# A change to a kernel

A Trainium2 kernel in raw Bass. Each change is traced through the code before it is run; then its result is given, and at the end why.

## The inputs

From the reference program:

~~~python
kernel_name = 'mk_metaformer_d1_conv_nhwc512_r4_04e763'
~~~

The reference program's inputs, by name, type and shape:

~~~text
x: float32 [4, 32, 49, 128]
L0_conv_Wq: float32 [128, 128]
L0_conv_Wk: float32 [128, 128]
L0_conv_Wv: float32 [128, 128]
L0_conv_Wp: float32 [128, 128]
L0_conv_bp: float32 [128]
L0_conv_wq: float32 []
L0_conv_wk: float32 []
L0_conv_wv: float32 []
L0_conv_wa: float32 []
L0_conv_wp: float32 []
L0_ffn_Wg: float32 [128, 8]
L0_ffn_W1: float32 [8, 128, 512]
L0_ffn_b1: float32 [8, 512]
L0_ffn_W2: float32 [8, 512, 128]
L0_ffn_b2: float32 [8, 128]
~~~

## The kernel

This version passes the check below. Parts that the changes do not touch are left out, as marked.

~~~python
from contextlib import ExitStack
import concourse.bass as bass
from concourse import mybir
ALU = mybir.AluOpType
ACT = mybir.ActivationFunctionType
AX = mybir.AxisListType
F32 = mybir.dt.float32
BF16 = mybir.dt.bfloat16
F32R = mybir.dt.float32r
I32 = mybir.dt.int32
F16 = mybir.dt.float16
class Steps:
    def __init__(self, engine, semaphore):
        self.engine, self.semaphore, self.base, self.count = engine, semaphore, 0, 0
    def mark(self, instruction):
        instruction.then_inc(self.semaphore, 1)
        self.count += 1
        return self.count
    def wait(self, mark):
        self.engine.wait_ge(self.semaphore, self.base + mark)
def metaformer_block(nc, x, Wq, Wk, Wv, Wp, bp, lif_w, Wg, W1, b1, W2, b2, out):
    T, B, N, C = x.shape
    TB = T * B
    E, _, HID = W1.shape
    HB = HID // 128
    HEADS = 8
    D = C // HEADS
    NPAD = 64
    PAIRS = TB // 2
    LN1_EPS, LN2_EPS, GATE_EPS = 1e-6, 1e-5, 1e-6
    TOK = TB * N
    TILES = TOK // 128
    R = 7
    G = TILES // R
# ... lines 35 to 41 stand in the diff
    W = R * 128
    GATE_CUTS = [0, 7, 15, 23, 30, 36, 39, 42, 45, TILES]
    GR = max(b - a for a, b in zip(GATE_CUTS, GATE_CUTS[1:]))
# ... lines 45 to 51 stand in the diff
    HALVES = ROWS // 128
    CAP = TOK + ROWS
    PIECES = 2 * TOK // ROWS + E - 1
    PIECES += -PIECES % 4
    PAYLOAD = C + 2
# ... lines 57 to 65 left out
    GATES = len(GATED)
# ... lines 67 to 75 left out
    def norm2_block(g):
        return (128 * GATED[g][1] - 1) // BC
    norm1_slot = {g: max(W * g // BC - 2, 0) if g else -1 for g in range(G)}
    norm2_slot = {g: norm2_block(g) + LAG + 1 for g in range(GATES)}
# ... lines 80 to 83 left out
    def norms(slot):
        return ([(0, g) for g in range(G) if norm1_slot[g] == slot]
                + [(1, g) for g in range(GATES) if norm2_slot[g] == slot])
# ... lines 87 to 95 stand in the diff
                early = turns + early
            else:
                late += turns
        return early, late
# ... lines 100 to 102 left out
    norm_rank = {x: i for i, x in enumerate(norm_order)}
    item_rank, ring = {}, {}
    for s in range(-1, END):
        ring[s] = ring_items(s)
        for it in ring[s][0] + ring[s][1]:
            item_rank[it] = len(item_rank)
    ctx = ExitStack()
    with ctx:
        def sb(name, shape, dt=F32):
            return ctx.enter_context(nc.sbuf_tensor(name, shape, dt))
        def sem(name):
            return ctx.enter_context(nc.semaphore(name))
        PS = ctx.enter_context(nc.psum_tensor("PS", [128, 8, 512], F32))
        RING, KVT_BANK, KV_BANK, Y_BANK, GATE_BANK, OUT_BANK = 0, 2, 3, 5, 6, 7
# ... lines 117 to 128 stand in the diff
        y_turned = [sb(f"y_turned{i}", [128, 1, YROWS], F16) for i in range(2)]
        HY = [sb(f"HY{i}", [128, BC]) for i in range(2)]
        VY = sb("VY", [128, BT, BC])
        ysp = [sb(f"ysp{i}", [128, BC], BF16) for i in range(2)]
        no_rows = sb("no_rows", [BLOCKS, (YROWS - BC) * C], F16)
        osp = sb("osp", [128, TOK], BF16)
        mask = sb("mask", [128, HEADS, D])
        identf = sb("identf", [128, 128])
# ... lines 137 to 143 stand in the diff
        bsg = sb("bsg", [128, 1])
# ... lines 145 to 150 stand in the diff
        Wg_s = sb("Wg_s", [128, E])
        W2_s = sb("W2_s", [128, E, HB, C])
        b1r = sb("b1r", [E * HB, 128])
        b1c = sb("b1c", [128, E * HB])
        b2b = sb("b2b", [128, E, C])
        rank = sb("rank", [128, E])
        score = sb("score", [128, TILES, 2])
        XG = [sb(f"XG{i}", [128, GR, PAYLOAD]) for i in range(SENDING)]
# ... lines 159 to 169 left out
        before = sb("before", [128, 128], BF16)
# ... lines 171 to 182 left out
        region_end = sb("region_end", [128, E], I32)
        rows_in = [sb(f"rows_in{i}", [128, HALVES, PAYLOAD]) for i in range(DEEP)]
        target = [sb(f"target{i}", [128, HALVES], I32) for i in range(DEEP)]
# ... lines 186 to 192 stand in the diff
        passed = spare[:, 0:2 * PIECES * E].rearrange("p (k j e) -> p k j e", k=2, e=E)
        tally = spare[:, 2 * PIECES * E:2 * PIECES * E + E * COUNTS].rearrange("p (e m) -> p e m", e=E)
        W1_s = H_all[:].rearrange("p i w s n -> p (i w s n)")[:, 0:E * HID].rearrange("p (e h) -> p e h", e=E)
        y_rows = nc.dram_tensor("y_rows", (BLOCKS * YROWS, C), F16, kind="Internal").ap()
        shares = ([xT[:, i * 2 * W:(i + 1) * 2 * W] for i in range(3)]
                  + [W1_s.rearrange("p e h -> p (e h)")[:, i * 2 * W:(i + 1) * 2 * W] for i in range(2)]
                  + [W2_s[:].rearrange("p e b c -> p (e b c)")[:, i * 2 * W:(i + 1) * 2 * W] for i in range(2)])
        shares = [a.rearrange("p (n k c) -> p n k c", k=2, c=C) for a in shares]
        by_expert = nc.dram_tensor("by_expert", (E * CAP + ROWS, PAYLOAD), F32, kind="Internal").ap()
        by_token = nc.dram_tensor("by_token", (2 * TOK, C), F32, kind="Internal").ap()
# ... lines 203 to 214 left out
        w_ready = sem("w_ready")
# ... lines 216 to 220 left out
        token_ready = sem("token_ready")
        xn_ready = sem("xn_ready")
        xt_turned = sem("xt_turned")
# ... lines 224 to 229 stand in the diff
        kv_masked = sem("kv_masked")
        y_done = sem("y_done")
        y_copied = sem("y_copied")
# ... lines 233 to 238 left out
        osp_ready = sem("osp_ready")
# ... lines 240 to 273 left out
        def _(sp):
            load_x = lambda g: sp.dma_start(X[:, R * g:R * g + R, :], x_v[:, R * g:R * g + R, :])
            load_x(0).then_inc(x_in[0], 16)
            sp.wait_ge(w_in, 16 * 7)
            for g in range(1, G):
                load_x(g).then_inc(x_in[g], 16)
            sp.dma_start(W2_s[:], W2.rearrange("e (b h) c -> h e b c", h=128)).then_inc(ffn_in, 16)
            sp.dma_start(b1r[:], b1.rearrange("e (b h) -> (e b) h", h=128)).then_inc(ffn_in, 16)
            sp.dma_start(b2b[:], b2.rearrange("e c -> (e c)").partition_broadcast(128)
                         .rearrange("p (e c) -> p e c", c=C)).then_inc(ffn_in, 16)
            sp.wait_ge(no_rows_set, 1)
            with nc.allow_non_contiguous_dma(reason="the rows between two blocks"):
# ... lines 286 to 291 stand in the diff
                with nc.allow_non_contiguous_dma(reason="a channel's tokens of one image"):
                    sp.dma_start(block[0:BC, :].rearrange("r c -> (r c)").rearrange("(b c n) -> c b n", b=SB, n=N),
                                 y_cols[i % 2][:]).then_inc(y_out[i % 2], 16)
                sp.wait_ge(y_out[i % 2], 16 * (i // 2 + 1))
                if i >= 2:
# ... lines 297 to 304 stand in the diff
            for e in range(E // 2):
                end = sp.value_load(region_end[0:1, e:e + 1], min_val=e * CAP, max_val=e * CAP + TOK)
                sp.dma_start(by_expert[bass.ds(end, ROWS), :].rearrange("(p a) c -> p a c", a=HALVES),
                             pad_src).then_inc(padded, 16)
            sp.wait_ge(pieces_ready, 1)
            sp.wait_ge(padded, 16 * (E + 1))
            for i in range(SENDING):
                last = max(g for g in range(GATES) if g % SENDING == i)
                sp.wait_ge(scattered[i], sent_until(last + SENDING))
            for j in range(PIECES):
                start = sp.value_load(piece_start[0:1, j:j + 1], min_val=0, max_val=E * CAP)
                sp.wait_ge(piece_read, j + 1)
                sp.dma_start(rows_in[j % DEEP][:], by_expert[bass.ds(start, ROWS), :]
                             .rearrange("(p a) c -> p a c", a=HALVES)).then_inc(piece_in[j % DEEP], 16)
            for b in range(DEEP):
                sp.wait_ge(rows_sent[b], 16 * HALVES * (PIECES // DEEP))
            sp.wait_ge(down_done, PIECES + AHEAD)
            for g in range(G):
                sp.dma_start(shares[g], by_token_v[:, R * g:R * g + R]).then_inc(shares_in[g], 16)
            for g in range(G):
                sp.wait_ge(out_ready, g + 1)
                sp.dma_start(out_v[:, R * g:R * g + R, :], X[:, R * g:R * g + R, :]).then_inc(stored, 16)
            sp.wait_ge(stored, 16 * G)
        @block.gpsimd
        def _(pool):
            steps = Steps(pool, pools)
            steps.mark(pool.memset(ones[:], 1.0))
            steps.mark(pool.memset(spikes[0][:, :, :, N:NPAD], 0.0))
            steps.mark(pool.memset(spikes[1][:, :, :, N:NPAD], 0.0))
            pool.memset(no_rows[:], 0.0).then_inc(no_rows_set, 1)
            steps.wait(3)
# ... lines 336 to 338 left out
            pool.affine_select(out=identb[:], in_=one, compare_op=ALU.is_equal, fill=0.0, base=0,
# ... lines 340 to 344 left out
            steps.wait(m)
# ... lines 346 to 350 left out
            pool.affine_select(out=before[:], in_=one, compare_op=ALU.is_ge, fill=0.0, base=-1,
                               pattern=[[1, 128]], channel_multiplier=-1).then_inc(consts, 1)
            pool.affine_select(out=upto[:], in_=ones[:, 0:E * E].rearrange("p (e f) -> p e f", f=E),
                               compare_op=ALU.is_ge, fill=0.0, base=0, pattern=[[1, E], [-1, E]],
# ... lines 355 to 360 left out
            m = steps.mark(pool.memset(pad_rows[:], 0.0))
            steps.wait(m)
            pool.memset(pad_rows[:, :, C:C + 1], SKIPPED).then_inc(consts, 1)
# ... lines 364 to 377 left out
            for j in range(PIECES):
# ... lines 379 to 381 left out
                pool.sem_inc(rows_taken, 1)
                for a in range(HALVES):
                    pool.indirect_dma_start(by_token, bass.IndirectOffsetOnAxis(
                        ap=target[b][:, a:a + 1], axis=0), rows_out[b][:, a, :], None,
                        bounds_check=last_row, oob_is_err=False).then_inc(rows_sent[b], 16)
        NCONST = 13
# ... lines 388 to 394 stand in the diff
                act.dma_start(Wg_s[:], Wg).then_inc(w_in, 16)
            act.wait_ge(w_in, 16 * 7)
            nc.scalar.activation(sg[:], lw[:], ACT.Exp, scale=-1.0).then_inc(lw_exp, 1)
            def spread(phase, g):
                act.wait_ge(var_ready, norm_rank[phase, g] + 1)
                cols = slice(*tiles(phase, g))
                nc.scalar.activation(ln[:, phase, 4, cols], ln[:, phase, 3, cols], ACT.Sqrt,
                                     bias=(lneps1, lneps2)[phase][:], scale=1.0 / C).then_inc(std_ready, 1)
            def normalise(phase, g):
# ... lines 404 to 406 left out
                elif g >= SENDING:
# ... lines 408 to 410 left out
                for n in range(k0, k1):
                    dst = XG[g % SENDING][:, n - k0, 0:C] if phase else XN[:, n - k0, :]
                    m = nc.scalar.activation(dst, X[:, n, :], ACT.Identity, scale=ln[:, phase, 5, n:n + 1],
                                             bias=ln[:, phase, 1, n:n + 1])
                m.then_inc(xn_ready, 1)
            def copy_item(item):
                kind, w, b, c = item
                n = item_rank[item]
                act.wait_ge(ring_done, n + 1)
                bank = PS[:, RING + n % 2, :]
                if kind == "turn":
                    k0, k1 = turn_cuts(w, b)[c]
# ... lines 423 to 443 stand in the diff
                    act.wait_ge(consts, NCONST)
                act.wait_ge(kv_done, i + 1)
                if i >= 2:
                    act.wait_ge(y_done, i - 1)
                for head in range(HEADS):
                    cols = slice(head * D, head * D + D)
                    src = PS[:, KV_BANK:KV_BANK + 2, :].rearrange("p h (i c) -> p h i c", i=4)[:, :, :, cols]
                    dst = KV[i % 2][:].rearrange("p i h c -> p h i c")[:, :, :, cols]
                    m = nc.scalar.activation(dst, src, ACT.Copy, scale=mask[:, head, 0:1])
                m.then_inc(kv_masked, 1)
            def copy_y(i):
                act.wait_ge(y_done, i + 1)
                if i >= 2:
                    act.wait_ge(y_out[i % 2], 16 * (i // 2))
                nc.scalar.activation(y_cols[i % 2][:].rearrange("p b n -> p (b n)"), PS[:, Y_BANK, 0:BC],
                                     ACT.Copy, scale=D ** -0.5).then_inc(y_copied, 1)
            def gate_exponents():
                act.wait_ge(gate_in, GATES)
                nc.scalar.activation(below[:], below[:], ACT.Exp).then_inc(gate_exp, 1)
                nc.scalar.activation(below2[:, 1], below2[:, 0], ACT.Exp).then_inc(gate_exp, 1)
            for slot in range(-1, END):
# ... lines 465 to 473 stand in the diff
                    copy_item(it)
                if 1 <= slot <= BLOCKS:
# ... lines 476 to 481 left out
                if 1 <= slot <= BLOCKS:
# ... lines 483 to 498 left out
            def gelu(j, b):
                e = expert_on_act(j)
                act.wait_ge(down_done, j + 1)
                for hb in range(HB):
                    act.wait_ge(up_done, HB * (j + AHEAD) + hb + 1)
                    nc.scalar.activation(hid[b][:, hb, :], PS[:, hb, 0:ROWS], ACT.Gelu,
                                         bias=b1c[:, bass.ds(e * HB + hb, 1)]).then_inc(gelu_done, 1)
            def set_w2(j, b):
                e = expert_on_act(j)
                act.wait_ge(down_done, j + 1)
                nc.scalar.activation(w2_now[b],
                                     W2_s[:].rearrange("p e b c -> p (e b c)")[:, bass.ds(e * HB * C, HB * C)],
                                     ACT.Copy).then_inc(w2_set, 1)
# ... lines 512 to 518 left out
            for g in range(G):
                act.wait_ge(shares_in[g], 16)
                for r in range(R):
                    n = R * g + r
                    m = nc.scalar.activation(shares[g][:, r, 1, :], shares[g][:, r, 1, :], ACT.Copy,
                                             scale=score[:, n, 1:2])
                m.then_inc(second_weighed, 1)
        @block.vector
        def _(v):
            steps = Steps(v, dve)
            do = steps.mark
            do(v.memset(lneps1[:], LN1_EPS))
            do(v.memset(lneps2[:], LN2_EPS))
            def chain(ins):
                steps.wait(do(ins))
            norm_mark = {}
            def norm_stats(phase, g, stage):
# ... lines 536 to 538 left out
                if stage == 0:
                    steps.wait(row_stats_step[0])
# ... lines 541 to 545 left out
                elif stage == 3:
                    steps.wait(norm_mark["gap"])
                    norm_mark["gap"] = do(v.tensor_tensor(l[:, 1, :], l[:, 1, :], l[:, 1, :], ALU.mult))
                elif stage == 4:
                    steps.wait(norm_mark["sum"])
                    norm_mark["mean"] = do(v.tensor_scalar(l[:, 0, :], l[:, 0, :], 0.5, None, ALU.mult))
                elif stage == 5:
                    steps.wait(max(norm_mark["gap"], norm_mark["squares"]))
                    v.scalar_tensor_tensor(l[:, 3, :], l[:, 1, :], C / 4.0, l[:, 2, :], ALU.mult,
                                           ALU.add).then_inc(var_ready, 1)
            row_stats_step = [0]
            def row_stats(rows):
                for k in rows:
                    row_stats_step[0] = do(v.bn_stats(stats[:, k, :], X[:, k, :]))
            def norm_stage(slot, point):
                for phase, g in norms(slot):
                    k0, k1 = tiles(phase, g)
                    if point == RESIDUAL_AT:
                        if phase:
                            add_residual(g)
                        else:
                            v.wait_ge(x_in[g], 16)
                    if STATS_AT <= point < NORM_AT:
                        share = -(-(k1 - k0) // (NORM_AT - STATS_AT))
                        first = k0 + share * (point - STATS_AT)
                        row_stats(range(min(first, k1), min(first + share, k1)))
                    norm_stats(phase, g, point - NORM_AT)
                    norm_spread(phase, g, point - SPREAD_AT)
            def spike_y(i, stage):
                state = VY[:, i % BT, :]
                first, last = i < BT, i >= BLOCKS - BT
                y = y_turned[i % 2][:, 0, 0:BC]
                potential = y if first else HY[i % 2][:]
                if stage == 0:
                    v.wait_ge(y_back[i % 2], 16 * (i // 2 + 1))
                    if not first:
# ... lines 582 to 588 stand in the diff
                    m.then_inc(ysp_ready, 1)
                    if last:
                        v.wait_ge(ysp_ready, i + 1)
                        v.sem_inc(hy_used, 1)
                elif not last:
                    v.scalar_tensor_tensor(state, potential, y_fires[:], potential, ALU.is_lt, ALU.mult
                                           ).then_inc(hy_used, 1)
            y_step = [0]
            def norm_spread(phase, g, stage):
# ... lines 598 to 602 left out
                elif stage == 1:
                    v.wait_ge(rstd_ready, norm_rank[phase, g] + 1)
                    if (phase, g) in ON_SCALAR:
                        v.scalar_tensor_tensor(l[:, 1, :], l[:, 0, :], -1.0, l[:, 5, :], ALU.mult,
                                               ALU.mult).then_inc(shift_ready, 1)
                elif stage == 2 and phase:
                    if g >= SENDING:
                        v.wait_ge(scattered[g % SENDING], sent_until(g))
                    v.tensor_copy(XG[g % SENDING][:, 0:k1 - k0, C], twice_token[:, k0:k1]).then_inc(token_ready, 1)
            def add_residual(g):
# ... lines 613 to 616 left out
                v.tensor_tensor(rows, PS[:, OUT_BANK, :].bitcast(BF16)[:, 0:128 * (k1 - k0)], rows,
                                ALU.add).then_inc(res_added, 1)
                v.wait_ge(res_added, g + 1)
            small = PS[:, GATE_BANK, 0:(GR + 1) * E].rearrange("p (r e) -> p r e", e=E)
            bc = lambda a: a.unsqueeze(2).to_broadcast([128, a.shape[1], E])
            gate_mark = {}
            def choose(g, stage):
# ... lines 624 to 630 left out
                after = lambda *names: steps.wait(max(gate_mark[n] for n in names))
# ... lines 632 to 664 left out
                elif stage == 11:
                    after("hit2")
                    v.tensor_tensor(chosen[:, 0:n, :], hit1, hit2, ALU.add).then_inc(chosen_ready, 1)
                    v.memset(chosen[:, n, :], 0.0).then_inc(chosen_ready, 1)
                elif stage == 12:
                    if g >= SENDING:
                        v.wait_ge(scattered[g % SENDING], sent_until(g))
                    v.tensor_copy(XG[g % SENDING][:, 0:n, C + 1], r1).then_inc(first_ready, 1)
            def rank_rows(g, stage):
# ... lines 674 to 676 left out
                after = lambda *names: steps.wait(max(gate_mark[n] for n in names))
# ... lines 678 to 686 left out
                elif stage == 2:
                    gate_mark["at2"] = do(v.tensor_tensor(t2, t, hit2, ALU.mult))
                elif stage == 3:
# ... lines 690 to 692 left out
                    with nc.allow_low_precision(reason="whole numbers below 2 ** 24"):
                        v.tensor_reduce(place[g % SENDING][:, 0, 0:n], d2, AX.X, ALU.add).then_inc(place_ready, 1)
                elif stage == 4:
                    after("at2")
                    with nc.allow_low_precision(reason="whole numbers below 2 ** 24"):
                        v.tensor_reduce(place[g % SENDING][:, 1, 0:n], t2, AX.X, ALU.add).then_inc(place_ready, 1)
                elif stage == 5:
                    v.tensor_tensor(filled[:], small[:, n, :], filled[:], ALU.add).then_inc(filled_ready, 1)
            def gate_shares():
                v.wait_ge(gate_exp, 2)
                e2, den = below2[:, 1], below2[:, 2]
                chain(v.tensor_reduce(den, below[:], AX.X, ALU.add))
                chain(v.scalar_tensor_tensor(den, den, GATE_EPS, e2, ALU.mult, ALU.add))
                chain(v.tensor_scalar(den, den, 1.0, None, ALU.add))
                chain(v.reciprocal(score[:, :, 0], den))
                chain(v.tensor_tensor(score[:, :, 1], e2, score[:, :, 0], ALU.mult))
                v.sem_inc(shares_ready, 1)
            def gate_stage(slot, point):
                for g in gate_group(slot, 2):
                    rank_rows(g, point)
                for g in gate_group(slot, 1):
                    choose(g, point - CHOOSE_FROM)
            def first_norm():
# ... lines 716 to 719 left out
                v.wait_ge(lw_exp, 1)
                chain(v.tensor_scalar(osg[:], sg[:], 1.0, None, ALU.add))
                do(v.tensor_copy(y_fires[:], osg[:, 3:4]))
# ... lines 723 to 728 stand in the diff
                for k in range(R):
                    m = v.tensor_scalar(XN[:, k, :], X[:, k, :], ln[:, 0, 0, k:k + 1], ln[:, 0, 5, k:k + 1],
                                        ALU.subtract, ALU.mult)
                    if k < R - 1:
# ... lines 733 to 749 stand in the diff
                v.wait_ge(wp_split, 1)
            v.sem_inc(piece_read, DEEP)
            v.sem_inc(rows_ready, AHEAD)
            first_norm()
            prepare_states()
            v.wait_ge(consts, NCONST)
# ... lines 756 to 807 stand in the diff
                        gate_stage(slot, point)
                if slot == 0:
                    split_wp()
            v.wait_ge(filled_ready, GATES)
            chain(v.tensor_copy(region_end[:], filled[:]))
            v.sem_inc(region_ready, 1)
            spread_to = lambda a, n: a.unsqueeze(1).to_broadcast([128, n, E])
            chain(v.tensor_tensor(count1[:, 0], filled[:], region[:], ALU.subtract))
            chain(v.tensor_tensor(tally, counts_at[:].unsqueeze(1).to_broadcast([128, E, COUNTS]),
                                  count1[:, 0].unsqueeze(2).to_broadcast([128, E, COUNTS]), ALU.is_lt))
            chain(v.tensor_reduce(count1[:, 1], tally, AX.X, ALU.add))
            chain(v.tensor_tensor(tally[:, :, 0:E], upto[:], spread_to(count1[:, 1], E), ALU.mult))
            chain(v.tensor_reduce(count1[:, 2], tally[:, :, 0:E], AX.X, ALU.add))
            chain(v.tensor_scalar(count1[:, 3], count1[:, 1], -float(ROWS), float(CAP), ALU.mult, ALU.add))
            chain(v.tensor_tensor(passed[:, 0], piece_no[:].unsqueeze(2).to_broadcast([128, PIECES, E]),
                                  spread_to(count1[:, 2], PIECES), ALU.is_ge))
            chain(v.tensor_reduce(piece_f[:, 0], passed[:, 0], AX.X, ALU.add))
            chain(v.tensor_scalar(piece_f[:, 0], piece_f[:, 0], E - 1.0, None, ALU.min))
            chain(v.tensor_scalar(piece_rank[:], piece_f[:, 0], -1.0, float(E), ALU.mult, ALU.add))
            chain(v.tensor_copy(piece_expert[:], piece_f[:, 0]))
            chain(v.tensor_tensor(passed[:, 1], passed[:, 0], spread_to(count1[:, 3], PIECES), ALU.mult))
            chain(v.tensor_reduce(piece_f[:, 1], passed[:, 1], AX.X, ALU.add))
            chain(v.scalar_tensor_tensor(piece_f[:, 1], piece_no[:], float(ROWS), piece_f[:, 1], ALU.mult, ALU.add))
            chain(v.tensor_scalar(piece_start[:], piece_f[:, 1], float(E * CAP), None, ALU.min))
# ... lines 832 to 834 left out
            v.tensor_copy(b1c[:], PS[:, 1, 0:E * HB]).then_inc(pieces_ready, 1)
            v.wait_ge(pieces_ready, 1)
            def set_up(j, b):
                e = v.value_load(piece_expert[0:1, j:j + 1], min_val=0, max_val=E - 1)
                w1 = W1_s.rearrange("p e h -> p (e h)")[:, bass.ds(e * HID, HID)]
                rows = PS[:, 6 + b % 2, 0:ROWS]
                v.wait_ge(up_done, HB * (j + 1))
# ... lines 842 to 845 left out
                v.tensor_tensor(w1_low[b % 2][:], w1, w1_high[b % 2][:].bitcast(F32), ALU.subtract).then_inc(w1_set, 1)
                v.wait_ge(piece_copied, 2 * j + 1)
                v.tensor_tensor(rows_low[b % 2][:], rows, rows_high[b % 2][:].bitcast(F32),
                                ALU.subtract).then_inc(piece_copied, 1)
            def set_target(j, b, n):
# ... lines 851 to 853 left out
                v.scalar_tensor_tensor(target[b][:], rows_in[b][:, :, C + 1], piece_rank[:, j:j + 1],
                                       rows_in[b][:, :, C], ALU.not_equal, ALU.add).then_inc(piece_read, 1)
            def add_b2(j, b):
                e = v.value_load(piece_expert[0:1, j:j + 1], min_val=0, max_val=E - 1)
                v.wait_ge(down_done, AHEAD + j + 1)
                b2_e = b2b[:].rearrange("p e c -> p (e c)")[:, bass.ds(e * C, C)]
                v.tensor_tensor(rows_out[b], PS[:, 4 + b % 2, 0:ROWS].rearrange("p (a c) -> p a c", a=HALVES),
                                b2_e.unsqueeze(1).to_broadcast([128, HALVES, C]), ALU.add).then_inc(rows_ready, 1)
# ... lines 862 to 874 left out
            for g in range(G):
                v.wait_ge(shares_in[g], 16)
                rows = X[:, R * g:R * g + R, :]
                for r in range(R):
                    n = R * g + r
                    m = do(v.scalar_tensor_tensor(X[:, n, :], shares[g][:, r, 0, :], score[:, n, 0:1], X[:, n, :],
                                                  ALU.mult, ALU.add))
                steps.wait(m)
                v.wait_ge(second_weighed, g + 1)
                v.tensor_tensor(rows, rows, shares[g][:, :, 1, :], ALU.add).then_inc(out_ready, 1)
        @block.tensor
        def _(pe):
            pe.wait_ge(consts, NCONST)
            pe.wait_ge(w_in, 16 * 7)
# ... lines 889 to 895 stand in the diff
                bank = PS[:, RING + n % 2, :]
                if n >= 2:
                    pe.wait_ge(ring_copied, n - 1)
                if kind == "turn":
                    first = tiles(w, b)[0]
                    k0, k1 = (k - first for k in turn_cuts(w, b)[c])
                    src = XG[b % SENDING] if w else XN
                    pe.wait_ge(xn_ready, norm_rank[w, b] + 1)
                    for r in range(k0, k1):
                        m = pe.transpose(bank[:, (r - k0) * 128:(r - k0) * 128 + 128], src[:, r, 0:C], identf[:])
                    m.then_inc(ring_done, 1)
# ... lines 907 to 935 stand in the diff
                if i:
                    pe.wait_ge(kv_masked, i)
                for a in range(4):
                    for par in range(2):
                        rows = slice(64 * par, 64 * par + N)
                        m = pe.matmul(PS[:, KV_BANK + par, a * 128:a * 128 + 128], KVT[i % 2][rows, 0, a, :],
                                      KVT[i % 2][rows, 1, a, :], start=True, stop=True)
# ... lines 943 to 956 stand in the diff
                for k in range(k0, k1):
                    m = pe.transpose(PS[:, OUT_BANK, :].bitcast(BF16)[:, (k - k0) * 128:(k - k0) * 128 + 128],
                                     osp[:, k * 128:k * 128 + 128], identb[:])
                m.then_inc(osp_turned, 1)
            small = PS[:, GATE_BANK, 0:(GR + 1) * E].rearrange("p (r e) -> p r e", e=E)
            def logits(g):
                pe.wait_ge(ring_copied, item_rank[last_turn(1, g)] + 1)
# ... lines 964 to 966 left out
                for n in range(k0, k1):
                    m = pe.matmul(small[:, n - k0, :], xT[:, n * 128:n * 128 + 128], Wg_s[:], start=True, stop=True)
# ... lines 969 to 977 left out
            pe.sem_inc(up_done, AHEAD * HB)
            pe.sem_inc(down_done, AHEAD)
            for slot in range(-1, END):
# ... lines 981 to 983 left out
                if 1 <= slot <= BLOCKS:
# ... lines 985 to 988 left out
                if 1 <= slot <= BLOCKS:
# ... lines 990 to 1001 left out
            pe.wait_ge(ring_copied, len(item_rank))
            pe.transpose(PS[:, 1, 0:E * HB], b1r[:], identf[0:E * HB, 0:E * HB]).then_inc(w_turned, 1)
# ... lines 1004 to 1008 left out
            def up(j, b, after_first=True):
                pe.wait_ge(w1_set, 2 * j + 2)
                pe.wait_ge(piece_copied, 2 * j + 2)
                for hb in range(HB):
                    if after_first:
                        pe.wait_ge(gelu_done, HB * (j - 1) + hb + 1)
# ... lines 1015 to 1019 left out
                    pe.matmul(PS[:, hb, 0:ROWS], low, rows, start=False, stop=True).then_inc(up_done, 1)
            def down(j, b):
                pe.wait_ge(w2_set, j + 1)
                pe.wait_ge(rows_ready, j + 1)
                pe.wait_ge(gelu_done, HB * (j + 1))
# ... lines 1025 to 1043 left out
def kernel(**inputs):
# ... lines 1045 to 1052 left out
    for name in _INS:
        a = np.ascontiguousarray(inputs[name])
        arrays[f"in_{name}"] = a
        args.append(nc.dram_tensor(f"in_{name}", a.shape, mb.dt.from_np(a.dtype), kind="ExternalInput").ap())
# ... lines 1057 to 1060 left out
~~~

## The check

Each version is built for the chip and then run in the instruction-level simulator with its race detector on. The run must end, and the outputs must be finite and agree with the reference within bounds. A version can fail by a data race, a semaphore race, a deadlock, NaN or inf, wrong values, a read of memory that it has not written, or a refusal by the build. The simulator fills memory that was never written with NaN and refuses most reads of bytes that still belong to an earlier tile. The race detector takes semaphore waits and drains, with what follows from them, as order. Queue order serves between TensorE's matmuls and transposes, except in the row-tile case below; on another engine it does not order a compute instruction's write after an earlier compute instruction's read, whatever the distance. It also counts as data races, when nothing orders them, two engines on one PSUM bank and 32-partition quadrant, reads included; two matmuls from different row tiles of one tiling mode into one bank and quadrant; and two Pool instructions in which different Q7 cores both read or both write the same 16 partitions, the cores being counted from each operand's start partition. A wait on an engine's compute instruction covers its earlier compute instructions. Most reads of SBUF or PSUM bytes last written under another tensor's name are refused, padding included.

## Change 1, to the kernel above

~~~diff
--- before.py
+++ after.py
@@ -35,7 +35,11 @@
     SB = 8
     BLOCKS = TB // SB
     BC = SB * N
-    LAG = 3
+    LAG = 4
+    TAIL = BLOCKS - LAG
+    GROUPS = 4
+    CL = C // GROUPS
+    KP, VP, QP, OP = 0, CL, 2 * CL, 3 * CL
     Y_BEHIND = 2
     SLOTS = BLOCKS + LAG
     assert C == 128 and TB == 128 and HID % 128 == 0 and TOK % (128 * R) == 0 and N <= NPAD and BC <= 512
@@ -45,7 +49,7 @@
     BT = BLOCKS // T
     CHOOSE_FROM = 11
     YROWS = BC + -BC % 16
-    Y_AT = 4
+    Y_AT = 6
     RESIDUAL_AT, STATS_AT, NORM_AT, SPREAD_AT = 1, 2, 6, 13
     ROWS = 256
     SENDING = 5
@@ -87,9 +91,9 @@
     def ring_items(slot):
         early, late = [], []
         if slot + 1 < BLOCKS:
-            early += [("qkv", w, slot + 1, 0) for w in range(3)]
-        if 0 <= slot + 1 - LAG < BLOCKS:
-            late.append(("qkv", 3, slot + 1 - LAG, 0))
+            early += [("qkv", j, slot + 1, 0) for j in range(GROUPS)]
+        if 0 <= slot - Y_BEHIND < BLOCKS:
+            late.append(("out", 0, slot - Y_BEHIND, 0))
         for phase, g in norms(slot):
             turns = [("turn", phase, g, c) for c in range(len(turn_cuts(phase, g)))]
             if slot < 0:
@@ -117,12 +121,13 @@
         X = sb("X", [128, TILES, C])
         XN = sb("XN", [128, R, C])
         xT = sb("xT", [128, TOK])
-        spikes = [sb(f"spikes{i}", [128, 3, SB, NPAD], BF16) for i in range(2)]
-        H_all = sb("H_all", [128, 3, 4, SB, N])
+        spikes = [sb(f"spikes{i}", [128, GROUPS, SB, NPAD], BF16) for i in range(2)]
+        q_spikes = [sb(f"q_spikes{i}", [128, SB, NPAD], BF16) for i in range(2)]
+        H_all = sb("H_all", [128, 3, GROUPS, SB, N])
         H = [H_all[:, i] for i in range(3)]
-        U = sb("U", [128, 4, N])
-        VV = sb("VV", [128, 4, N])
-        OM = sb("OM", [128, 4, N])
+        VV = sb("VV", [128, GROUPS, N])
+        VN = sb("VN", [128, N])
+        o_cols = [sb(f"o_cols{i}", [128, BC]) for i in range(2)]
         KVT = [sb(f"KVT{i}", [128, 2, 4, 128], BF16) for i in range(2)]
         KV = [sb(f"KV{i}", [128, 4, 2, 128], BF16) for i in range(2)]
         y_cols = [sb(f"y_cols{i}", [128, SB, N], F16) for i in range(2)]
@@ -137,7 +142,8 @@
         identb = sb("identb", [128, 128], BF16)
         ones = sb("ones", [128, 128])
         wrow = sb("wrow", [128, 4, C])
-        wT = sb("wT", [128, 4, C])
+        wT = sb("wT", [128, GROUPS, 3, CL])
+        WpT = sb("WpT", [128, C])
         wpT = sb("wpT", [128, 3, C], BF16)
         wres = VY[:].rearrange("p n b -> p (n b)")[:, 0:2 * C].rearrange("p (a b) -> p a b", a=2)
         bp_c = sb("bp_c", [128, 1])
@@ -145,6 +151,8 @@
         lw = sb("lw", [128, 5])
         sg = sb("sg", [128, 5])
         osg = sb("osg", [128, 5])
+        part_sg = sb("part_sg", [128, 1])
+        part_osg = sb("part_osg", [128, 1])
         y_fires = sb("y_fires", [128, 1])
         stats = sb("stats", [128, TILES, 6])
         ln = sb("ln", [128, 2, 6, TILES])
@@ -186,7 +194,7 @@
         lneps1 = sb("lneps1", [128, 1])
         lneps2 = sb("lneps2", [128, 1])
         hid = [sb(f"hid{i}", [128, HB, ROWS]) for i in range(2)]
-        w2_now = [sb(f"w2_now{i}", [128, HB * C])[:] for i in range(2)]
+        w2_now = [a[:].rearrange("p w a c -> p (w a c)").bitcast(F32) for a in KVT]
         rows_out = [osp[:].bitcast(F32)[:, i * ROWS:(i + 1) * ROWS].rearrange("p (a c) -> p a c", a=HALVES)
                     for i in range(DEEP)]
         spare = VY[:].rearrange("p n b -> p (n b)")
@@ -224,6 +232,12 @@
         ring_done = sem("ring_done")
         ring_copied = sem("ring_copied")
         block_done = sem("block_done")
+        q_in = [sem(f"q_in{i}") for i in range(2)]
+        o_copied = sem("o_copied")
+        o_in = [sem(f"o_in{i}") for i in range(2)]
+        osp_in = [sem(f"osp_in{i}") for i in range(2)]
+        v_done = sem("v_done")
+        v_in = sem("v_in")
         kvt_turned = sem("kvt_turned")
         kvt_copied = sem("kvt_copied")
         kv_done = sem("kv_done")
@@ -286,6 +300,24 @@
                 sp.dma_start(y_rows.rearrange("(i r) c -> i (r c)", r=YROWS)[:, BC * C:YROWS * C],
                              no_rows[:]).then_inc(rows_padded, 16)
             sp.wait_ge(rows_padded, 16)
+            def move_q(i):
+                sp.wait_ge(block_done, i + 1)
+                if i >= 2:
+                    sp.wait_ge(y_done, i - 1)
+                for j in range(GROUPS):
+                    sp.dma_start(q_spikes[i % 2][CL * j:CL * j + CL], spikes[i % 2][QP:QP + CL, j]).then_inc(q_in[i % 2], 16)
+            def move_osp(ob):
+                src = spikes[(ob + LAG) % 2]
+                with nc.allow_non_contiguous_dma(reason="an image's spikes without padding"):
+                    for j in range(GROUPS):
+                        sp.dma_start(osp[CL * j:CL * j + CL, BC * ob:BC * ob + BC].rearrange("p (s n) -> p s n", n=N),
+                                     src[OP:OP + CL, j, :, 0:N]).then_inc(osp_in[ob % 2], 16)
+            def move_out(ob):
+                sp.wait_ge(o_copied, ob + 1)
+                sp.wait_ge(block_done, ob + LAG - 2)
+                for j in range(GROUPS):
+                    sp.dma_start(H[(ob + LAG) % 3][OP:OP + CL, j].rearrange("p s n -> p (s n)"),
+                                 o_cols[ob % 2][CL * j:CL * j + CL, :]).then_inc(o_in[ob % 2], 16)
             def reshape_y(i):
                 block = y_rows[i * YROWS:i * YROWS + YROWS, :]
                 sp.wait_ge(y_copied, i + 1)
@@ -297,8 +329,13 @@
                     sp.wait_ge(hy_used, i - 1)
                 sp.dma_start_transpose(y_turned[i % 2][:], block).then_inc(y_back[i % 2], 16)
             for i in range(BLOCKS):
+                move_q(i)
+                if i >= LAG:
+                    move_osp(i - LAG)
+                if 0 <= i - Y_BEHIND < TAIL:
+                    move_out(i - Y_BEHIND)
                 reshape_y(i)
-            sp.wait_ge(osp_ready, BLOCKS)
+            sp.wait_ge(osp_ready, BLOCKS - TAIL)
             sp.dma_start(W1_s, W1.rearrange("e c h -> c e h")).then_inc(w1_in, 16)
             sp.wait_ge(region_ready, 1)
             pad_src = pad_rows[:]
@@ -388,7 +425,7 @@
         @block.scalar
         def _(act):
             with nc.allow_non_contiguous_dma(reason="a column of biases"):
-                for i, w in enumerate((Wq, Wk, Wv, Wp)):
+                for i, w in enumerate((Wk, Wv, Wq, Wp)):
                     act.dma_start(wrow[:, i, :], w).then_inc(w_in, 16)
                 act.dma_start(lw[:], lif_w.partition_broadcast(128)).then_inc(w_in, 16)
                 act.dma_start(bp_c[:], bp.rearrange("(c a) -> c a", a=1)).then_inc(w_in, 16)
@@ -423,21 +460,30 @@
                     nc.scalar.activation(xT[:, 128 * k0:128 * k1], bank[:, 0:128 * (k1 - k0)],
                                          ACT.Copy).then_inc(ring_copied, 1)
                     return
-                slot = b + (LAG if w == 3 else 0)
-                if slot >= 3:
-                    act.wait_ge(block_done, slot - 2)
-                dst = H[slot % 3][:, w].rearrange("p s n -> p (s n)")
                 src = bank[:, 0:BC]
-                if w == 3:
+                if kind == "out":
+                    if b >= TAIL:
+                        act.wait_ge(block_done, b + LAG - 2)
+                        dst = H[(b + LAG) % 3][:, 0].rearrange("p s n -> p (s n)")
+                    else:
+                        if b >= 2:
+                            act.wait_ge(o_in[b % 2], 16 * GROUPS * (b // 2))
+                        dst = o_cols[b % 2][:]
                     nc.scalar.activation(dst, src, ACT.Identity, scale=sg[:, 4:5],
                                          bias=bsg[:, 0:1]).then_inc(ring_copied, 1)
-                else:
-                    nc.scalar.activation(dst, src, ACT.Copy, scale=sg[:, w:w + 1]).then_inc(ring_copied, 1)
+                    act.wait_ge(ring_copied, n + 1)
+                    act.sem_inc(o_copied, 1)
+                    return
+                if b >= 3:
+                    act.wait_ge(block_done, b - 2)
+                nc.scalar.activation(H[b % 3][0:OP, w].rearrange("p s n -> p (s n)"), src[0:OP], ACT.Copy,
+                                     scale=part_sg[0:OP]).then_inc(ring_copied, 1)
             def copy_kvt(i):
                 act.wait_ge(kvt_turned, i + 1)
                 if i >= 2:
                     act.wait_ge(kv_done, i - 1)
-                nc.scalar.activation(KVT[i % 2][:].rearrange("p w a c -> p (w a c)"), PS[:, KVT_BANK, :].bitcast(BF16),
+                nc.scalar.activation(KVT[i % 2][:].rearrange("p w a (j c) -> p (a j) w c", c=CL),
+                                     PS[:, KVT_BANK, :].bitcast(BF16).rearrange("p (r w c) -> p r w c", w=2, c=CL),
                                      ACT.Copy).then_inc(kvt_copied, 1)
             def mask_kv(i):
                 if i == 0:
@@ -465,9 +511,15 @@
                 if slot < 0:
                     spread(0, 0)
                     act.wait_ge(w_turned, 1)
-                    nc.scalar.activation(wT[:].rearrange("p a c -> p (a c)"), PS[:, 0, :],
+                    nc.scalar.activation(wT[:].rearrange("p j w c -> p w j c"),
+                                         PS[:, 0, 0:3 * C].rearrange("p (w j c) -> p w j c", w=3, c=CL),
                                          ACT.Copy).then_inc(w_ready, 1)
+                    nc.scalar.activation(WpT[:], PS[:, 0, 3 * C:4 * C], ACT.Copy).then_inc(w_ready, 1)
                     act.wait_ge(sg_ready, 1)
+                if slot == BLOCKS:
+                    act.wait_ge(v_done, 1)
+                    for j in range(GROUPS):
+                        act.dma_start(VN[CL * j:CL * j + CL, :], VV[OP:OP + CL, j]).then_inc(v_in, 16)
                 if 1 <= slot <= BLOCKS:
                     copy_kvt(slot - 1)
                 for it in ring[slot][0][:1]:
@@ -582,7 +634,7 @@
                         y_step[0] = do(v.scalar_tensor_tensor(potential, state, osg[:, 3:4], y, ALU.mult, ALU.add))
                 elif stage == 1:
                     if i >= 2:
-                        v.wait_ge(ring_done, item_rank["qkv", 3, i - 2, 0] + 1)
+                        v.wait_ge(ring_done, item_rank["out", 0, i - 2, 0] + 1)
                     if not first:
                         steps.wait(y_step[0])
                     m = v.tensor_scalar(ysp[i % 2][:], potential, y_fires[:], None, ALU.is_ge)
@@ -723,6 +775,10 @@
                 chain(v.reciprocal(sg[:], osg[:]))
                 chain(v.tensor_scalar(osg[:], sg[:], -1.0, 1.0, ALU.mult, ALU.add))
                 v.wait_ge(w_in, 16 * 7)
+                for at, col in ((KP, 1), (VP, 2), (QP, 0), (OP, 4)):
+                    do(v.tensor_copy(part_sg[at:at + CL], sg[at:at + CL, col:col + 1]))
+                    do(v.tensor_copy(part_osg[at:at + CL], osg[at:at + CL, col:col + 1]))
+                v.wait_ge(dve, steps.count)
                 v.tensor_tensor(bsg[:], bp_c[:], sg[:, 4:5], ALU.mult).then_inc(sg_ready, 1)
                 norm_spread(0, 0, 0)
                 norm_spread(0, 0, 1)
@@ -733,17 +789,12 @@
                         do(m)
                 m.then_inc(xn_ready, 1)
             def prepare_states():
-                do(v.memset(OM[:], 1.0))
-                do(v.memset(U[:], 0.0))
-                steps.wait(steps.count)
-                for w, col in enumerate((0, 1, 2, 4)):
-                    do(v.tensor_scalar(OM[:, w, :], OM[:, w, :], osg[:, col:col + 1], None, ALU.mult))
+                do(v.memset(VV[:], 0.0))
                 steps.wait(steps.count)
             def split_wp():
-                v.wait_ge(w_ready, 1)
-                WpT = wT[:, 3, :]
-                chain(v.tensor_copy(wpT[:, 0, :], WpT))
-                chain(v.tensor_tensor(wres[:, 0, :], WpT, wpT[:, 0, :], ALU.subtract))
+                v.wait_ge(w_ready, 2)
+                chain(v.tensor_copy(wpT[:, 0, :], WpT[:]))
+                chain(v.tensor_tensor(wres[:, 0, :], WpT[:], wpT[:, 0, :], ALU.subtract))
                 chain(v.tensor_copy(wpT[:, 1, :], wres[:, 0, :]))
                 chain(v.tensor_tensor(wres[:, 1, :], wres[:, 0, :], wpT[:, 1, :], ALU.subtract))
                 v.tensor_copy(wpT[:, 2, :], wres[:, 1, :]).then_inc(wp_split, 1)
@@ -756,52 +807,50 @@
             chain(v.tensor_copy(filled[:], region[:]))
             for slot in range(END):
                 if slot < SLOTS:
-                    lo = 0 if slot < BLOCKS else 3
-                    hi = 4 if slot >= LAG else 3
-                    h, cur = H[slot % 3], slice(lo, hi)
-                    last = ("qkv", 3, slot - LAG, 0) if slot >= LAG else ("qkv", 2, slot, 0)
-                    v.wait_ge(ring_copied, item_rank[last] + 1)
+                    ob = slot - LAG
+                    h = H[slot % 3]
+                    if slot < BLOCKS:
+                        parts = 128 if ob >= 0 else OP
+                        state, decay = VV[0:parts], part_osg[0:parts]
+                        at = lambda st: h[0:parts, :, st, :]
+                        v.wait_ge(ring_copied, item_rank["qkv", GROUPS - 1, slot, 0] + 1)
+                        if ob >= 0:
+                            v.wait_ge(o_in[ob % 2], 16 * GROUPS * (ob // 2 + 1))
+                    else:
+                        state, decay = VN[:], osg[:, 4:5]
+                        at = lambda st: h[:, 0, st, :]
+                        v.wait_ge(ring_copied, item_rank["out", 0, ob, 0] + 1)
+                        v.wait_ge(v_in, 16 * GROUPS)
                     for st in range(SB):
-                        if slot < BLOCKS:
-                            m = do(v.tensor_tensor(h[:, cur, st, :], U[:, cur, :], h[:, cur, st, :], ALU.add))
-                        else:
-                            m = do(v.scalar_tensor_tensor(h[:, 3, st, :], VV[:, 3, :], osg[:, 4:5], h[:, 3, st, :],
-                                                          ALU.mult, ALU.add))
+                        m = do(v.scalar_tensor_tensor(at(st), state, decay, at(st), ALU.mult, ALU.add))
                         y_turn = st == Y_AT and 0 <= slot - Y_BEHIND < BLOCKS
                         norm_stage(slot, 3 * st)
                         gate_stage(slot, 3 * st)
                         if y_turn:
                             spike_y(slot - Y_BEHIND, 0)
                         steps.wait(m)
-                        m = do(v.scalar_tensor_tensor(VV[:, cur, :], h[:, cur, st, :], 1.0,
-                                                      h[:, cur, st, :], ALU.is_lt, ALU.mult))
-                        norm_stage(slot, 3 * st + 1)
-                        gate_stage(slot, 3 * st + 1)
-                        if y_turn:
-                            spike_y(slot - Y_BEHIND, 1)
+                        m = do(v.scalar_tensor_tensor(state, at(st), 1.0, at(st), ALU.is_lt, ALU.mult))
+                        for point in (3 * st + 1, 3 * st + 2):
+                            norm_stage(slot, point)
+                            gate_stage(slot, point)
+                            if y_turn:
+                                spike_y(slot - Y_BEHIND, point - 3 * st)
                         steps.wait(m)
-                        if slot < BLOCKS:
-                            m = do(v.tensor_tensor(U[:, cur, :], VV[:, cur, :], OM[:, cur, :], ALU.mult))
-                        norm_stage(slot, 3 * st + 2)
-                        gate_stage(slot, 3 * st + 2)
-                        if y_turn:
-                            spike_y(slot - Y_BEHIND, 2)
-                        steps.wait(m)
+                    if slot == BLOCKS - 1:
+                        v.sem_inc(v_done, 1)
                     if slot < BLOCKS:
                         if slot >= 2:
-                            v.wait_ge(y_done, slot - 1)
-                        out_s = spikes[slot % 2][:, :, :, 0:N]
-                        m = v.tensor_scalar(out_s, h[:, 0:3, :, :], 1.0, None,
-                                            ALU.is_ge)
-                        m.then_inc(block_done, 1)
-                    if slot >= LAG:
-                        ob = slot - LAG
-                        m = v.tensor_scalar(osp[:, BC * ob:BC * ob + BC],
-                                            h[:, 3].rearrange("p s n -> p (s n)"), 1.0, None, ALU.is_ge)
-                        m.then_inc(osp_ready, 1)
-                        if slot >= BLOCKS:
-                            v.wait_ge(osp_ready, ob + 1)
-                            v.sem_inc(block_done, 1)
+                            v.wait_ge(kvt_turned, slot - 1)
+                            v.wait_ge(q_in[slot % 2], 16 * GROUPS * (slot // 2))
+                        if ob >= 2:
+                            v.wait_ge(osp_in[ob % 2], 16 * GROUPS * (ob // 2))
+                        v.tensor_scalar(spikes[slot % 2][0:parts, :, :, 0:N], h[0:parts], 1.0, None,
+                                        ALU.is_ge).then_inc(block_done, 1)
+                    else:
+                        v.tensor_scalar(osp[:, BC * ob:BC * ob + BC], h[:, 0].rearrange("p s n -> p (s n)"), 1.0, None,
+                                        ALU.is_ge).then_inc(osp_ready, 1)
+                        v.wait_ge(osp_ready, ob - TAIL + 1)
+                        v.sem_inc(block_done, 1)
                 else:
                     for point in range(3 * SB):
                         norm_stage(slot, point)
@@ -889,7 +938,7 @@
             for i in range(4):
                 m = pe.transpose(PS[:, 0, i * 128:i * 128 + 128], wrow[:, i, :], identf[:])
             m.then_inc(w_turned, 1)
-            pe.wait_ge(w_ready, 1)
+            pe.wait_ge(w_ready, 2)
             def ring_item(item):
                 kind, w, b, c = item
                 n = item_rank[item]
@@ -907,29 +956,27 @@
                     if item == last_turn(w, b):
                         pe.wait_ge(ring_done, n + 1)
                         pe.sem_inc(xt_turned, 1)
-                elif w < 3:
+                elif kind == "qkv":
                     g = (BC * (b + 1) - 1) // W
                     pe.wait_ge(ring_copied, item_rank[last_turn(0, g)] + 1)
-                    pe.matmul(bank[:, 0:BC], wT[:, w, :], xT[:, BC * b:BC * b + BC], start=True,
-                              stop=True).then_inc(ring_done, 1)
+                    pe.matmul(bank[0:OP, 0:BC], wT[:, w].rearrange("p w c -> p (w c)"), xT[:, BC * b:BC * b + BC],
+                              start=True, stop=True).then_inc(ring_done, 1)
                 else:
                     pe.wait_ge(wp_split, 1)
                     pe.wait_ge(ysp_ready, b + 1)
                     for part in range(3):
                         m = pe.matmul(bank[:, 0:BC], wpT[:, part, :], ysp[b % 2][:], start=(part == 0), stop=(part == 2))
                     m.then_inc(ring_done, 1)
-            def pair(w, p):
-                p *= 2
-                return spikes[p // SB % 2][:, w, p % SB:p % SB + 2, :].rearrange("p h n -> p (h n)")
             def turn_kv(i):
                 pe.wait_ge(block_done, i + 1)
                 if i:
                     pe.wait_ge(kvt_copied, i)
                 bank = PS[:, KVT_BANK, :].bitcast(BF16)
-                for w in range(2):
-                    for a in range(4):
-                        k = (w * 4 + a) * 128
-                        m = pe.transpose(bank[:, k:k + 128], pair(1 + w, 4 * i + a), identb[:])
+                for a in range(4):
+                    for j in range(GROUPS):
+                        k = (a * GROUPS + j) * 2 * CL
+                        pair = spikes[i % 2][0:QP, j, 2 * a:2 * a + 2, :].rearrange("p h n -> p (h n)")
+                        m = pe.transpose(bank[:, k:k + 2 * CL], pair, identb[0:QP, 0:QP])
                 m.then_inc(kvt_turned, 1)
             def key_value(i):
                 pe.wait_ge(kvt_copied, i + 1)
@@ -943,14 +990,19 @@
                 m.then_inc(kv_done, 1)
             def query(i):
                 pe.wait_ge(kv_masked, i + 1)
+                pe.wait_ge(q_in[i % 2], 16 * GROUPS * (i // 2 + 1))
                 if i:
                     pe.wait_ge(y_copied, i)
                 for image in range(SB):
                     m = pe.matmul(PS[:, Y_BANK, N * image:N * image + N], KV[i % 2][:, image // 2, image % 2, :],
-                                  spikes[i % 2][:, 0, image, 0:N], start=True, stop=True)
+                                  q_spikes[i % 2][:, image, 0:N], start=True, stop=True)
                 m.then_inc(y_done, 1)
             def turn_out(g):
-                pe.wait_ge(osp_ready, norm2_block(g) + 1)
+                last = min(norm2_block(g), TAIL - 1)
+                for ob in range(max(last - 1, 0), last + 1):
+                    pe.wait_ge(osp_in[ob % 2], 16 * GROUPS * (ob // 2 + 1))
+                if norm2_block(g) >= TAIL:
+                    pe.wait_ge(osp_ready, norm2_block(g) - TAIL + 1)
                 if g:
                     pe.wait_ge(res_added, g)
                 k0, k1 = GATED[g]
~~~

### Trace

**Step 1. Hunks in order.**
- Constants: LAG 4, TAIL, GROUPS, CL=32, row offsets KP/VP/QP/OP = 0/32/64/96; Y_AT 6.
- `ring_items`: four qkv items by channel group; an "out" item for block slot-2.
- Buffers: `spikes` with four groups, new `q_spikes`, `VN`, `o_cols`, `WpT`, `part_sg`, `part_osg`; `U`, `OM` gone; `w2_now` becomes a view of `KVT`.
- Semaphores: `q_in`, `o_copied`, `o_in`, `osp_in`, `v_done`, `v_in`.
- SP: `move_q`, `move_osp`, `move_out`; final wait is `BLOCKS - TAIL`.
- Scalar: weight order, `copy_item`, `copy_kvt`, weight copies, VN DMAs.
- Vector: `spike_y` key, part scalars, `split_wp`, slot loop.
- Tensor: `w_ready` 2, qkv matmul, `turn_kv`, `query`, `turn_out`.

**Step 2. Sizes.** Seven output groups, `GATE_CUTS` up to 45 before TILES and BC<=512 suit N=49: BC=392, BLOCKS=16, TAIL=12, SLOTS=20. SBUF growth: spikes +2048, q_spikes +2048, o_cols +3136, VN +196, WpT +512, wT -512; removed U and OM -1568, w2_now -4096. Net is about 1.8 KB, and the total cannot be formed from the printed lines.

**Step 3. Weights and layout.** `wrow` is now K, V, Q, Wp. The copy `"p (w j c) -> p w j c"` into `wT` seen as `p w j c` gives lhsT `wT[:, j]` of 96 columns: K channels 32j.. at rows 0-31, V at 32-63, Q at 64-95. `part_sg` uses columns 1, 2, 0, 4 for those rows, which matches the old numbering (0 q, 1 k, 2 v, 4 out). Who orders `part_sg` for Scalar? `v.wait_ge(dve, steps.count)` precedes `sg_ready`, which Scalar waits for. Bank 0 is reused by ring item 0 only after `w_ready` 2, both increments being Scalar's. `split_wp` reads `WpT` after the same count.

**Step 4. The turn.** `spikes[0:64, j, 2a:2a+2, :]` is [64,128]; its transpose is [128,64] at k=(4a+j)*64. Last k=960, end 1024 bf16, exactly one bank. Starts are even and pairs aligned, so the Trainium skill's PSUM rule for 2-byte transposes is kept. `copy_kvt` reads r=(a j), w, c and writes w*512+a*128+j*32+c; a and j merge because 128=4*32. K lands in half 0 and V in half 1, as `key_value` expects. All sixteen transposes use row tile 0 of one mode, so no row tiles meet in KVT_BANK.

**Step 5. Spikes reuse.** Slot 2 overwrites spikes[0]: `kvt_turned >= 1` closes the K,V reads of block 0; `q_in[0] >= 64` closes four DMAs of `move_q(0)`. Slot 6 (ob=2) needs `osp_in[0] >= 64`, the move of ob 0. Slot 15: `kvt_turned` 14, `q_in[1]` 448, ob=11, `osp_in[1]` 320. All match. `move_q` also reads padding; Pool's memsets precede `no_rows_set`, which SP has waited for.

**Step 6. q_spikes.** `move_q(2)` waits `y_done >= 1`, so `query(0)` has read. `query(i)` waits `q_in[i%2] >= 64*(i//2+1)`. Can `move_q(i+2)` fill the count early? It is issued after `query(i)` finished, which itself had the full count. No.

**Step 7. o_cols to H.** Scalar writes `o_cols[b%2]` for b=2 after `o_in[0] >= 64`. `o_copied` follows a wait on `ring_copied` n+1, so it means completion. `move_out(0)` needs `block_done >= 2`: slot 1, the previous user of H[4%3=1]. Slot 4 waits `o_in[0] >= 64`. For b=12, Scalar writes H[1][:,0] after `block_done >= 14`, slot 13 being H[1]'s last user; b=15 needs 17, slot 16, whose `v.sem_inc(block_done)` follows its own `osp_ready` wait. Rows 96+c, group j receive channels 32j+c, with decay `osg` column 4.

**Step 8. Does SP's serial order close a cycle?** SP trip i: block i done, then out(i-2) copied (Scalar slot i, from a spike at slot i), then y(i) copied (slot i+1). Vector slot i+1 needs `o_in` of i-3 from trip i-1 and `y_back` of i-1, also trip i-1. Trip 2 serves slot 4; trip 13 issues `move_out(11)` for slot 15. Both of these needs, `o_in` and `y_back`, point to an earlier trip. `turn_out` for block nb<12 waits for `move_osp` in trip nb+4, ahead of that trip's `reshape_y`, while the residual stands at slot nb+5.

**Step 9. The tail.** `v_done` follows `steps.wait(m)` of slot 15's last state update; Scalar at slot 16 moves four [32,49] pieces to VN, and Vector waits `v_in` 64. VV is not written afterwards. `osp_ready` now counts four: `turn_out` asks nb-12+1 and both parities of `osp_in` up to block 11; SP asks 4 before overwriting H with W1. Consistent.

**Step 10. Removed step wait.** Points 3st+1 and 3st+2 now run with no wait between them. For `spike_y`, stage 1 reads `potential` and writes `ysp`; stage 2 writes `state`, whose read in stage 0 is closed by `steps.wait(y_step[0])` in stage 1. For the norm and gate stages, does some stage lean on the lost wait? Slots from SLOTS on run all points in a bare `for point in range(3 * SB)` with no step waits, and phase 1 at slot 20 goes through it; visible stages carry `after(...)` or `steps.wait`. The middle lines of `rank_rows` and `choose` are left out; stage 2's `t2` shows no wait of its own.

**Step 11. Y_AT 6.** `ysp` comes at point 19 rather than 13. Could Scalar block in the late out item before a spread that Vector needs? Formerly `norm_stage(slot, 13)` already stood before the spike of point 13, so spread stage 0 had to be served ahead of it. The scatter wait at point 15 concerns g-5 (g=5 at slot 17, g=0 from slot 7), long finished. No cycle appears.

**Step 12. Fused state and alias.** `state*decay + h` replaces U + h with the same two operations. Rows 96-127 of VV are zeroed in `prepare_states`, so slot 4 starts from zero. `w2_now`: 1024 bf16 are 512 fp32, HB*C if HID=512; Scalar writes it after `mask_kv(15)` had waited `kv_done` 16, so KVT's last readers are finished. The view keeps KVT's name.

**Step 13. Weighing.** No fault is established. The riskiest new access is the DMA into H rows 96-127, closed by `block_done >= ob + LAG - 2` before it and `o_in` after it. Residual risks are the unseen gate stages after the removed wait and the unseen SBUF total. The forecast is a pass.

Verdict before the run: it passes the check (chance of passing: 77 in 100).

### Result

The version passed the check.

## Why change 1 passed

A near version failed with a data race:

~~~text
PsumBankConflict: PSUM bank conflict (core 0): PE WRITE(PS) and the earlier Activation READ(PS) both use PSUM bank 0, partitions 0-31, and nothing orders them: the earlier instruction is Activation instruction #11 and engine PE is only synchronized with Activation instructions through #10.
Prior Instruction I-1941 : ACT Activation out=[dt.float32@WpT_set:[[128, 128], [1, 128]]] in=[dt.float32@PS_set+384:[[4096, 128], [1, 128]], 0, 1, 0] func=ActivationFunctionType.Copy  update:S[w_ready]++1
[cut]
~~~

From that version to this one:

~~~diff
--- before.py
+++ after.py
@@ -939,5 +939,5 @@
                 m = pe.transpose(PS[:, 0, i * 128:i * 128 + 128], wrow[:, i, :], identf[:])
             m.then_inc(w_turned, 1)
-            pe.wait_ge(w_ready, 1)
+            pe.wait_ge(w_ready, 2)
             def ring_item(item):
                 kind, w, b, c = item
~~~

The pass depends on one Scalar copy having become two. `wT[:]` is now filled from `PS[:, 0, 0:3 * C]`, and a second `nc.scalar.activation(WpT[:], PS[:, 0, 3 * C:4 * C], ACT.Copy)` reads the rest of the same bank. Each increments `w_ready` by 1. The tensor engine then reuses bank 0: ring item 0 takes `PS[:, RING + n % 2, :]` with n = 0. `pe.wait_ge(w_ready, 2)` holds it until both reads have completed.

The near version kept `pe.wait_ge(w_ready, 1)`. Its message names the pair: a PE write and Activation instruction #11, whose output is `WpT_set` and whose input is `PS_set+384`, with PE "only synchronized with Activation instructions through #10". So the first increment, likely the `wT` copy's, let PE go on while the `WpT` read was still unordered. The PE write's id and its item are not printed, so item 0 is likely.

The deciding rule is the check's own: two engines on one PSUM bank and quadrant are a race, reads included. The Trainium skill's PSUM page states the same hazard for the chip, whichever columns are touched. The near version was not run on a chip. `split_wp` waits for 2 as well, because it reads `WpT`.

The trace in hindsight. Step 3 decided it: it paired "Bank 0 is reused by ring item 0 only after `w_ready` 2" with the two Scalar increments, which is exactly the line the near version lacked. The trace then named another place, the DMA into H rows 96-127, as the riskiest. Its waits also hold.

One clause of step 10 is too broad: not all visible stages carry `after(...)` or `steps.wait`, since stage 12 of `choose` and stage 5 of `rank_rows` show neither. 

Step 10 rested on left-out lines of `choose` and `rank_rows`, and step 2 could not form the SBUF total. The pass settles both for this build and simulation: the space fits, and no race followed from running points 3st+1 and 3st+2 without a wait between them. Step 11's slots for the gate groups rest on `GATED`, whose definition is left out.

To carry over. When one copy out of a PSUM bank is split into two that each increment the semaphore, check that every engine which reuses the bank or reads the second result is ordered after both copies, for example by a wait for the new total.
